# A change to a kernel

A Trainium2 kernel in raw Bass. Each change is traced through the code before it is run; then its result is given, and at the end why.

## The inputs

From the reference program:

~~~python
kernel_name = 'mk_cond_seq_d4_seqx_r8_6bc75e'
~~~

The reference program's inputs, by name, type and shape:

~~~text
x: float32 [16, 128, 128]
cond_1024: float32 [16, 128]
mask_BxSxSx11_ik0: int32 [16, 128, 128, 11]
mask_Bx1xSxS_ff0: float32 [16, 1, 128, 128]
L0_cond_ln_g: float32 [128]
L0_cond_ln_b: float32 [128]
L0_cond_Wg: float32 [128, 128]
L0_cond_bg: float32 [128]
L0_cond_Wb: float32 [128, 128]
L0_cond_bb: float32 [128]
L0_cond_Wqkv: float32 [384, 128]
L0_cond_bqkv: float32 [384]
L0_cond_Wp: float32 [128, 128]
L0_cond_bp: float32 [128]
L0_cond_W1: float32 [512, 128]
L0_cond_b1: float32 [512]
L0_cond_W2: float32 [128, 512]
L0_cond_b2: float32 [128]
L1_cond_W_self: float32 [128, 256]
L1_cond_b_self: float32 [128]
L1_cond_w_bias: float32 [11]
L1_cond_b_bias: float32 []
L1_cond_Wq: float32 [2, 128, 128]
L1_cond_bq: float32 [2, 128]
L1_cond_Wk: float32 [2, 128, 128]
L1_cond_bk: float32 [2, 128]
L1_cond_Wout: float32 [2, 16, 8, 128]
L1_cond_bout: float32 [2, 128]
L2_cond_ln_w: float32 [128]
L2_cond_ln_b: float32 [128]
L2_cond_cond_w: float32 [128, 256]
L2_cond_cond_b: float32 [256]
L2_cond_proj_in_w: float32 [128, 4096]
L2_cond_attn_proj_w: float32 [1024, 128]
L2_cond_attn_proj_b: float32 [128]
L2_cond_ff_proj_w: float32 [512, 128]
L2_cond_ff_proj_b: float32 [128]
L3_cond_w_proj: float32 [256, 128]
L3_cond_b_proj: float32 [256]
L3_cond_rms_weight: float32 [128]
~~~

## The kernel

This version passes the check below. Parts that the changes do not touch are left out, as marked.

~~~python
from contextlib import ExitStack
import concourse.bass as bass
from concourse import mybir
F32 = mybir.dt.float32
F32R = mybir.dt.float32r
BF16 = mybir.dt.bfloat16
I32 = mybir.dt.int32
ALU = mybir.AluOpType
ACT = mybir.ActivationFunctionType
AX = mybir.AxisListType.X
NB, S, D = 16, 128, 128
P = 128
H0, HD0 = 16, 8
G = 4
NC0 = H0 // G
NG, NL = 20, 11
HC = 6
NC1 = 3
H1P = HC * NC1
GM = 4
GN = S // GM
H2, HD2, ROT = 16, 64, 32
FF = 4 * D
W2P = 3 * H2 * HD2 // NB
EPS = 1e-5
NEG = -9000000000000000.0
BIG_ROUND = 12582912.0
def columns(*pieces):
    at, out = 0, {}
    for name, width in pieces:
        out[name] = (at, at + width)
        at += width
    return out, at
W0_COLS, W0_N = columns(("q", NC0 * P), ("k", NC0 * P), ("v", D))
W1_COLS, W1_N = columns(("wp0", D), ("self", D), ("q", 2 * D), ("k", 2 * D), ("out", 2 * H1P * HD0))
WC_COLS, WC_N = columns(("gb", 2 * D), ("self_q", D), ("sb", 2 * D), ("proj", 2 * D))
ROW_COLS, ROW_N = columns(("gb0", 2 * D), ("ln_g0", D), ("ln_b0", D), ("cond_b", 2 * D), ("ln_w2", D),
                          ("ln_b2", D), ("b_proj", 2 * D), ("rms_w", D))
BC_COLS, BC_N = columns(("bv0", D), ("bp0", D), ("b_self", D), ("bout", 2 * D), ("attn_b", D), ("ff_b", D),
                        ("w_bias", NL), ("b_bias", 1))
COL_COLS, COL_N = columns(("bq1", 2), ("bk1", 2), ("part_q", 1), ("part_k", 1))
CST_COLS, CST_N = columns(("ident", P), ("bd_k", H0 * NG), ("bd_v", NC1 * HC * HD0), ("cos", ROT), ("sin", ROT), ("sel4", NC0), ("sel8", H2 // 2))
def need(engine, sem, value):
    if isinstance(value, int) and value <= 0:
        return
    engine.wait_ge(sem, value)
def slots(engine, slot, first, last, total):
    for t in range(first):
        slot(t, t % 2)
    with engine.Fori(first // 2, last // 2) as i:
        for u in range(2):
            slot(2 * i + u, u)
    for t in range(last, total):
        slot(t, t % 2)
def one(b):
    return slice(b, b + 1) if isinstance(b, int) else bass.ds(b, 1)
def live(b):
    return not isinstance(b, int) or 0 <= b < NB
def build(nc, x, cond_t, cond_r, w0, bias_qk0, w1, wc, rows, bc, cols, cst_d, adj, w2, attn_w, ff_w, mask, mask_t, out,
          upto=3, dump=None):
    ctx = ExitStack()
    with ctx:
        def sb(name, shape, dt=F32, where=ctx):
            return where.enter_context(nc.sbuf_tensor(name, shape, dt))
        def sem(name):
            return ctx.enter_context(nc.semaphore(name))
        bank = [ctx.enter_context(nc.psum_tensor(f"bank{i}", [P, 512], F32)) for i in range(8)]
        X = sb("X", [P, NB, D])
        bc_sb = sb("bc_sb", [P, BC_N])
        cols_sb = sb("cols_sb", [P, COL_N])
        cst_sb = sb("cst_sb", [P, CST_N])
        carrier = sb("carrier", [P, 1])
        identB = sb("identB", [P, P], BF16)
        sel0 = sb("sel0", [P, NC0, P], BF16)
        eps_c = sb("eps_c", [P, 1])
        neg_half = sb("neg_half", [P, NB])
        AB0T = sb("AB0T", [P, 2, NB])
        AB2T = sb("AB2T", [P, 2, NB])
        w1_sb = sb("w1_sb", [P, W1_N])
        w2h = sb("w2h", [P, 3 * H2 * HD2], F32R)
        w2l = sb("w2l", [P, 3 * H2 * HD2], F32R)
        w_ff = sb("w_ff", [P, 2 * FF])
        w_at = sb("w_at", [P, H2 * HD2 // P, D])
        w_fo = sb("w_fo", [P, FF // P, D])
        def bcv(name):
            a, b = BC_COLS[name]
            return bc_sb[:, a:b]
        def cst(name):
            a, b = CST_COLS[name]
            return cst_sb[:, a:b]
        ident = cst("ident")
        early = ExitStack()
        l0 = early
        AB0 = sb("AB0", [P, NB, 2 * D], F32, l0)
        w0_sb = sb("w0_sb", [P, W0_N], F32, l0)
        bqk_raw = sb("bqk_raw", [NC0, 2 * P], F32, l0)
        bqk_part = sb("bqk_part", [NC0, 3, 2 * P], BF16, l0)
        bqk_rest = sb("bqk_rest", [NC0, 2, 2 * P], F32, l0)
        bqk = sb("bqk", [3 * NC0, 2 * P], BF16, l0)
        sel12 = sb("sel12", [3 * NC0, NC0, S], BF16, l0)
        mean0 = sb("mean0", [P, NB, 2], F32, l0)
        rstd0 = sb("rstd0", [P, NB], F32, l0)
        xn = sb("xn", [P, D], F32, l0)
        ut = sb("ut", [P, D], F32, l0)
        rnd = sb("rnd", [P, 2, NC0 * P], F32R, l0)
        pack = sb("pack", [P, 2, 2, NC0, S], F32R, l0)
        V0 = sb("V0", [P, 2, H0, HD0 + 1], F32, l0)
        m0 = sb("m0", [P, G, NC0], F32, l0)
        nm0 = sb("nm0", [P, P], BF16, l0)
        mT0 = sb("mT0", [P, S], BF16, l0)
        P0 = sb("P0", [P, 2, G * S], F32, l0)
        rc0 = sb("rc0", [P, H0], F32, l0)
        at0 = sb("at0", [P, D], F32, l0)
        at0T = sb("at0T", [P, D], F32, l0)
        xb0 = sb("xb0", [P, D], F32, l0)
        h1 = sb("h1", [P, 2, D], F32, l0)
        st0 = sb("st0", [P, 6], F32, l0)
        mv0 = sb("mv0", [P, 2, 2], F32, l0)
        ve0 = sb("ve0", [P, 1], F32, l0)
        rs0 = sb("rs0", [P, 2, 1], F32, l0)
        hb0 = sb("hb0", [P, 2, D], F32, l0)
        tn0 = sb("tn0", [P, D], F32, l0)
        l1 = early
        QP1 = sb("QP1", [P, NB, D], F32, l1)
        adj0 = sb("adj0", [P, NB, NG * NL], I32, l1)
        adj1 = sb("adj1", [GM * NG, NB, GN * NL], I32, l1)
        labF0 = sb("labF0", [P, NG * NL], F32, l1)
        labF1 = sb("labF1", [GM * NG, GN * NL], F32, l1)
        lab0 = sb("lab0", [P, NG * NL], F32, l1)
        lab1 = sb("lab1", [GM * NG, GN * NL], F32, l1)
        cnt0 = sb("cnt0", [P, NB, NG], F32, l1)
        cnt1 = sb("cnt1", [GM * NG, NB, GN], F32, l1)
        vb0 = sb("vb0", [P, NB, NG], F32, l1)
        vb1 = sb("vb1", [GM * NG, NB, GN], F32, l1)
        w2raw = sb("w2raw", [P, 3 * H2 * HD2], F32, early)
        raw = ExitStack()
        siluT = sb("siluT", [P, NB], F32, raw)
        cabs = sb("cabs", [NB, D], F32, raw)
        wabs = sb("wabs", [P, 2 * D], F32, raw)
        onesP = sb("onesP", [P, P], F32, raw)
        sb2 = sb("sb2", [NB, 2 * D], F32, raw)
        R2 = sb("R2", [NB, 2 * D], F32, raw)
        R3 = sb("R3", [NB, 2 * D], F32, raw)
# ... lines 144 to 166 left out
        qT1 = sb("qT1", [P, 2, 2, S], F32, l1)
        kbd = sb("kbd", [P, 2, 2, H0 * NG], F32, l1)
        VW = sb("VW", [HC * NG, 2, 2, H1P, HD0 + 1], F32, l1)
        aff = sb("aff", [P, 2, H0 * NG], F32, l1)
        mx1 = sb("mx1", [P, 2, H0], F32, l1)
        ex1 = sb("ex1", [P, 2, H1P * NG], F32, l1)
        exT = sb("exT", [HC * NG, 2, NC1 * S], F32, l1)
        rc1 = sb("rc1", [P, 2, H0], F32, l1)
        on1 = sb("on1", [P, 2, D], F32, l1)
        sum1 = sb("sum1", [P, 3, D], F32, l1)
# ... lines 177 to 218 left out
        scr0 = nc.dram_tensor("scr0", (NB, 2 * D), F32, kind="Internal").ap()
        scr3 = nc.dram_tensor("scr3", (NB, 2 * D), F32, kind="Internal").ap()
        scr1 = nc.dram_tensor("scr1", (NB, D), F32, kind="Internal").ap()
        def w1c(name):
            a, b = W1_COLS[name]
            return w1_sb[:, a:b]
        def row(name):
            a, b = ROW_COLS[name]
            return rows_sb[:, a:b]
        def w0c(name):
            a, b = W0_COLS[name]
            return w0_sb[:, a:b]
        def wcc(name):
            a, b = WC_COLS[name]
            return wc_sb[:, a:b]
        d_x = [sem(f"d_x{n}") for n in range(4)]
        d_cond, d_w0, d_bc, d_w1 = sem("d_cond"), sem("d_w0"), sem("d_bc"), sem("d_w1")
        d_scr0, d_ab0, d_bqk = sem("d_scr0"), sem("d_ab0"), sem("d_bqk")
        s_const = sem("s_const")
        s_idr = sem("s_idr")
        s_gb0, s_R0, s_R0T, s_AB0T = sem("s_gb0"), sem("s_R0"), sem("s_R0T"), sem("s_AB0T")
# ... lines 240 to 252 left out
        a_u = sem("a_u")
        a_qk = sem("a_qk")
        a_v = sem("a_v")
        a_rnd = sem("a_rnd")
# ... lines 257 to 425 left out
        def _(pe):
# ... lines 427 to 450 left out
            pe.wait_ge(d_bqk, 48)
            pe.wait_ge(s_const, 7)
            pe.wait_ge(s_idr, 1)
            pe.wait_ge(s_AB0T, 1)
            def l0_slot(t, u):
                g, f, e = t, t - 1, t - 2
                front, att, end = live(g), live(f), live(e)
                v = 1 - u
                def scores(r):
                    rows_r = slice(32 * r, 32 * r + 32)
                    if r == 0:
                        need(pe, a_pack, 2 * f + 2)
                        need(pe, a_P, NC0 * f)
                    if r == 3:
                        need(pe, a_max, NC0 * f + 1)
                    for c in range(NC0):
                        last = pe.matmul(bank[3 + r % 3][:, c * S:(c + 1) * S], pack[rows_r, v, 0, c, :],
                                         pack[rows_r, v, 1, c, :], start=True, stop=True)
                    last.then_inc(a_S, 1)
                def scores_t(r):
                    rows_r = slice(32 * r, 32 * r + 32)
                    if r == 0:
                        need(pe, a_mTs, f + 1)
                    if r == 3:
                        need(pe, a_P, NC0 * f + 1)
                    for c in range(NC0):
                        dst = bank[3 + (r + 1) % 3][:, c * S:(c + 1) * S]
                        pe.matmul(dst, pack[rows_r, v, 1, c, :], pack[rows_r, v, 0, c, :], start=True, stop=False)
                        last = pe.matmul(dst, sel0[32 * r:32 * r + 8, c, :], mT0[32 * r:32 * r + 8, :],
                                         start=False, stop=True)
                    last.then_inc(a_ST, 1)
                def values(r):
                    need(pe, a_P, NC0 * f + r + 1)
                    if r == 0:
                        need(pe, a_V, f + 1)
                        need(pe, a_at, f)
                    for c in range(NC0):
                        h = G * c + r
                        last = pe.matmul(bank[6][:, h * (HD0 + 1):(h + 1) * (HD0 + 1)],
                                         P0[:, r % 2, c * S:(c + 1) * S], V0[:, v, h, :], start=True, stop=True)
                    last.then_inc(a_PV, 1)
                def project(n, name):
                    need(pe, a_pack, 2 * g - 1 + n)
                    pe.matmul(bank[1 + n][:, :], bqk[:, n * P:(n + 1) * P],
                              sel12[:, :, :].rearrange("p c s -> p (c s)"), start=True, stop=False)
                    for c in range(NC0):
                        last = pe.matmul(bank[1 + n][:, c * S:(c + 1) * S], w0c(name)[:, c * P:(c + 1) * P],
                                         ut[:, :], start=False, stop=(c == NC0 - 1))
                    last.then_inc(a_qk, 1)
                if att:
                    scores(0)
                    scores(1)
                if front:
                    need(pe, a_xn, g + 1)
                    need(pe, a_h1, g - 2)
                    pe.transpose(bank[0][:, 0:S], xn[:, :], ident).then_inc(a_xnT, 1)
                if att:
                    scores(2)
                if end:
                    need(pe, a_at, e + 1)
                    need(pe, a_mTs, e + 1)
                    pe.transpose(bank[7][:, 256:384], at0[:, :], ident).then_inc(a_atT, 1)
                if front:
                    need(pe, a_u, g + 1)
                    project(0, "q")
                if end:
                    need(pe, a_atS, e + 1)
                    pe.matmul(bank[0][:, 256:384], at0T[:, :], w1_sb[:, W1_COLS["wp0"][0]:W1_COLS["wp0"][1]],
                              start=True, stop=True).then_inc(a_o, 1)
                if att:
                    scores(3)
                if front:
                    need(pe, a_mTs, g - 1)
                    pe.matmul(bank[7][:, 0:D], ut[:, :], w0c("v"), start=True, stop=True).then_inc(a_v, 1)
                    project(1, "k")
                if att:
                    need(pe, a_nm, 2 * f + 2)
                    need(pe, a_V, min(g + 1, NB) if isinstance(g, int) else g + 1)
                    pe.matmul(bank[7][:, 128:256], nm0[:, :], identB[:, :], start=True, stop=True)\
                        .then_inc(a_mT, 1)
                    scores_t(0)
                    scores_t(1)
                    values(0)
                    scores_t(2)
                    values(1)
                    scores_t(3)
                    values(2)
                    values(3)
            pe.wait_ge(d_w1, 16)
            for n in range(16):
                pe.matmul(bank[1][:, :], bqk[:, 0:P], sel12[:, :, :].rearrange("p c s -> p (c s)"), start=True, stop=True)
            slots(pe, l0_slot, 4, NB - 2, NB + 2)
            if upto < 1:
                return
            pe.wait_ge(g_bc, 4)
            for n in range(NB // GM):
                last = pe.transpose(bank[1][:, n * GM * NG:(n + 1) * GM * NG],
                                    vb1[:, GM * n:GM * (n + 1), :].rearrange("p a c -> p (a c)"),
                                    ident[0:GM * NG, 0:GM * NG])
            last.then_inc(g_bcT, 1)
            pe.wait_ge(g_bc, 5)
            pe.wait_ge(a_h1, NB)
            def l1_slot(t, u):
                f, a = t, t - 1
                front, att = live(f), live(a)
                v = 1 - u
                if att:
                    for d in range(2):
                        need(pe, b_qs, 2 * a + 2)
                        need(pe, b_kbd, 2 * a + 2)
                        need(pe, b_aff, 2 * a - 1 + d)
                        pe.matmul(bank[3 + d][:, 0:H0 * NG], qT1[:, v, d, :], kbd[:, v, d, :], start=True,
                                  stop=True).then_inc(b_S, 1)
                if front:
                    need(pe, b_xs, f + 1)
                    need(pe, b_sTs, 2 * f)
                    pe.transpose(bank[0][:, 0:S], xs[:, :], ident).then_inc(b_xT, 1)
                    need(pe, b_xTs, f + 1)
                    pe.matmul(bank[0][:, 128:256], xT1[:, :], w1c("self"), start=True, stop=True).then_inc(b_sf, 1)
                if att:
                    weighted(0, a, v)
                if front:
                    need(pe, b_self, f + 1)
                    pe.transpose(bank[0][:, 256:384], selfTok[:, u, :], ident).then_inc(b_sT, 1)
# ... lines 575 to 615 left out
            def l2_slot(t, u):
                g, f, a = t, t - 1, t - 2
                lead, front, att = live(g), live(f), live(a)
                v = 1 - u
                def project(j):
                    n = 8 * f + j
                    if j == 0:
                        need(pe, c_ul, f + 1)
                    if j == 0:
                        need(pe, c_gel, f)
                    elif j == 1:
                        need(pe, c_ff, f)
                    elif j <= 5:
                        need(pe, c_cp, 4 * f + j - 1)
                    else:
                        need(pe, c_V, 2 * f + j - 5)
                    dst = bank[1 + j % 2]
                    if j < 6:
                        c0 = (0, 1024, 512, 1536, 2048, 2560)[j]
                        cs = slice(c0, c0 + 512)
                        pe.matmul(dst[:, :], uTh[:, v, :], w2h[:, cs], start=True, stop=False)
                        pe.matmul(dst[:, :], uTh[:, v, :], w2l[:, cs], start=False, stop=False)
                        last = pe.matmul(dst[:, :], uTl[:, v, :], w2h[:, cs], start=False, stop=True)
                    else:
                        c0 = FF if j == 6 else 0
                        for c in range(FF // P):
                            last = pe.matmul(dst[:, c * S:(c + 1) * S], w_ff[:, c0 + c * P:c0 + (c + 1) * P],
                                             uT2[:, v, :], start=True, stop=True)
                    last.then_inc(c_pj, 1)
                def turn(j):
                    need(pe, c_rot, 4 * f + j + 1)
                    if j == 0:
                        need(pe, c_OTs, 2 * (f - 1))
                    else:
                        need(pe, c_Ts, 4 * f + j)
                    for c in range(4):
                        last = pe.transpose(bank[3][:, c * S:(c + 1) * S], qkt[:, j % 2, c * P:(c + 1) * P], ident)
                    last.then_inc(c_T, 1)
                def rough(r):
                    h0, c0 = 64 * (r % 2), 4 * (r // 2)
                    need(pe, c_B, 4 * f + 2 * (r // 2) + 2)
                    need(pe, c_jk, 16 * f + 4 * r)
                    for c in range(4):
                        last = pe.matmul(bank[7][:, c * S:(c + 1) * S], qkB[h0:h0 + 64, 0, c0 + c, :],
                                         qkB[h0:h0 + 64, 1, c0 + c, :], start=True, stop=True)
                    last.then_inc(c_G, 1)
                def scores_t(r):
                    h0, c0 = 64 * (r % 2), 4 * (r // 2)
                    need(pe, c_SM, 4 * a + r - 1)
                    if r == 0:
                        need(pe, c_mTs, a + 1)
                    for c in range(4):
                        dst = bank[4 + r % 2][:, c * S:(c + 1) * S]
                        pe.matmul(dst, qkT[h0:h0 + 64, u, 1, c0 + c, :], qkT[h0:h0 + 64, u, 0, c0 + c, :],
                                  start=True, stop=False)
                        last = pe.matmul(dst, sel2[h0:h0 + 24, c0 + c, :], mT2[h0:h0 + 24, :],
                                         start=False, stop=True)
                    last.then_inc(c_ST, 1)
                def values(r):
                    half, c0 = r % 2, 4 * (r // 2)
                    need(pe, c_P, 4 * a + r + 1)
                    need(pe, c_O, 4 * a + r)
                    if r == 0:
                        need(pe, c_V, 2 * a + 2)
                        need(pe, c_x3, a)
                    for c in range(4):
                        last = pe.matmul(bank[6][:, c * (HD2 + 1):(c + 1) * (HD2 + 1)],
                                         P2[:, r % 2, c * S:(c + 1) * S], V2[:, u, 2 * (c0 + c) + half, :],
                                         start=True, stop=True)
                    last.then_inc(c_PV, 1)
                if att:
                    scores_t(0)
                if front:
                    project(0)
                    project(1)
                if att:
                    scores_t(1)
                    values(0)
                if front:
                    project(2)
                    turn(0)
                if att:
                    scores_t(2)
                    values(1)
                if front:
                    project(3)
                    turn(1)
                if att:
# ... lines 704 to 709 left out
                if front:
                    project(4)
                    turn(2)
                    rough(0)
                    project(5)
                if att:
                    values(3)
                if front:
                    rough(1)
                    turn(3)
                    project(6)
                    rough(2)
                    project(7)
                    rough(3)
                if att:
# ... lines 725 to 739 left out
                if att:
                    need(pe, c_OTs, 2 * a + 2)
                    need(pe, c_ff, a + 1)
                    for c in range(FF // P):
                        pe.matmul(bank[6][:, 384:512], ffT[:, u, c, :], w_fo[:, c, :], start=(c == 0), stop=False)
                    for c in range(HC2):
                        last = pe.matmul(bank[6][:, 384:512], OT2[:, c, :], w_at[:, c, :], start=False,
                                         stop=(c == HC2 - 1))
                    last.then_inc(c_o, 1)
            slots(pe, l2_slot, 4, NB, NB + 2)
        @block.vector
        def _(dve):
# ... lines 752 to 787 left out
            def step(instruction):
                k = next(steps)
                instruction.then_inc(s_q, 1)
                dve.wait_ge(s_q, k)
# ... lines 792 to 824 left out
            def input_of(n):
                need(dve, a_xnT, n)
                dve.tensor_scalar(xn[:, :], X[:, n, :], mean0[:, n, 0:1], rstd0[:, one(n)],
                                  ALU.subtract, ALU.mult).then_inc(a_xn, 1)
            def l0_slot(t, u):
                g, f, e, z = t, t - 1, t - 2, t - 3
                v = 1 - u
                def maxima(r):
                    need(dve, a_S, NC0 * f + r + 1)
                    if r == 0:
                        need(dve, a_nm, 2 * f)
                    dve.tensor_reduce(m0[:, r, :], bank[3 + r % 3][:, :].rearrange("p (c k) -> p c k", c=NC0),
                                      AX, ALU.max).then_inc(a_max, 1)
                def packed(n):
                    need(dve, a_rnd, 2 * g + 1 + n)
                    need(dve, a_ST, NC0 * (g - 1))
                    dve.tensor_tensor(pack[:, u, n, :, :].rearrange("p c s -> p (c s)"), bank[1 + n][:, :],
                                      rnd[:, n, :], ALU.subtract).then_inc(a_pack, 1)
# ... lines 843 to 847 left out
                    need(dve, a_x1, z)
                    dve.scalar_tensor_tensor(out=tn0[:, :], in0=h1[:, v, :], scalar=mv0[:, v, 0:1],
                                             in1=AB0[:, z, 0:D], op0=ALU.subtract, op1=ALU.mult).then_inc(a_tn, 1)
                if live(f):
                    maxima(2)
                if live(e):
                    need(dve, a_o, e + 1)
                    need(dve, a_xb, e + 1)
                    need(dve, a_x1, e - 1)
                    need(dve, a_hb, e - 1)
                    dve.tensor_tensor(h1[:, u, :], bank[0][:, 256:384], xb0[:, :], ALU.add).then_inc(a_h1, 1)
                if live(f):
                    maxima(3)
                if live(z):
                    need(dve, a_tn, z + 1)
                    need(dve, a_hb, z + 1)
                    dve.scalar_tensor_tensor(out=X[:, z, :], in0=tn0[:, :], scalar=rs0[:, v, :],
                                             in1=hb0[:, v, :], op0=ALU.mult, op1=ALU.add).then_inc(a_x1, 1)
                if live(f):
                    need(dve, a_max, NC0 * f + NC0)
                    need(dve, a_mT, f)
                    cols0 = nm0[:, :].rearrange("p (r c) -> p r c", r=G)
                    dve.tensor_scalar(cols0[:, :, 0:NC0], m0[:, :, :], -1.0, None, ALU.mult).then_inc(a_nm, 1)
                    need(dve, a_nm, 2 * f + 1)
                    dve.scalar_tensor_tensor(out=cols0[:, :, NC0:2 * NC0], in0=m0[:, :, :], scalar=-1.0,
                                             in1=cols0[:, :, 0:NC0], op0=ALU.mult, op1=ALU.subtract)\
                        .then_inc(a_nm, 1)
                if live(g):
                    need(dve, a_v, g + 1)
                    need(dve, a_PV, NC0 * (g - 1))
                    dve.tensor_tensor(V0[:, u, :, 0:HD0], bank[7][:, 0:D].rearrange("p (h d) -> p h d", h=H0),
                                      bcv("bv0").rearrange("p (h d) -> p h d", h=H0), ALU.add).then_inc(a_V, 1)
                    packed(0)
                if live(e):
                    need(dve, a_h1, e + 1)
                    dve.bn_stats(st0[:, :], h1[:, u, :]).then_inc(a_bn, 1)
                if live(g):
                    packed(1)
                if live(e):
                    need(dve, a_bn, 2 * e + 1)
                    need(dve, a_rs, e - 1)
                    dve.memset(carrier[:, :], 0.0)
                    dve.bn_aggr(mv0[:, u, :], st0[:, :]).then_inc(a_bn, 1)
                if live(f):
                    for n, (flt, lab, cnt, vb) in enumerate(((labF0, lab0, cnt0, vb0), (labF1, lab1, cnt1, vb1))):
                        need(dve, g_flt, 2 * f + 1 + n)
                        dve.tensor_reduce(cnt[:, f, :], flt[:, :].rearrange("p (m l) -> p m l", l=NL),
                                          AX, ALU.add).then_inc(g_cnt, 1)
                        need(dve, g_lab, 2 * f + 1 + n)
                        dve.tensor_reduce(vb[:, f, :], lab[:, :].rearrange("p (m l) -> p m l", l=NL),
                                          AX, ALU.add).then_inc(g_vb, 1)
                if live(g + 1):
                    input_of(g + 1)
                if live(f):
                    need(dve, a_PV, NC0 * f + NC0)
                    O = bank[6][:, 0:H0 * (HD0 + 1)].rearrange("p (h d) -> p h d", h=H0)
                    dve.reciprocal(rc0[:, :], O[:, :, HD0]).then_inc(a_rc, 1)
                    need(dve, a_rc, f + 1)
                    need(dve, a_atT, f)
                    dve.scalar_tensor_tensor(out=at0[:, :].rearrange("p (h d) -> p h d", h=H0), in0=O[:, :, 0:HD0],
                                             scalar=1.0 / D ** 0.5,
                                             in1=rc0[:, :].unsqueeze(2).to_broadcast([P, H0, HD0]),
                                             op0=ALU.mult, op1=ALU.mult).then_inc(a_at, 1)
            dve.wait_ge(d_ab0, 16)
            dve.wait_ge(s_const, 7)
            input_of(0)
            slots(dve, l0_slot, 4, NB - 2, NB + 3)
            if upto < 1:
                return
            dve.wait_ge(g_cnt, 2 * NB)
            dve.wait_ge(g_vb, 2 * NB)
            for cnt, vb in ((cnt0, vb0), (cnt1, vb1)):
                dve.tensor_scalar(cnt[:, :, :], cnt[:, :, :], 0.0, NEG, ALU.is_le, ALU.mult).then_inc(g_bc, 1)
            dve.wait_ge(g_bc, 2)
            bias1 = bcv("b_bias")
            dve.scalar_tensor_tensor(out=Bc[:, :, 0, :], in0=vb0[:, :, :], scalar=bias1, in1=cnt0[:, :, :],
                                     op0=ALU.add, op1=ALU.add).then_inc(g_bc, 1)
            dve.scalar_tensor_tensor(out=vb1[:, :, :], in0=vb1[:, :, :], scalar=bias1[0:GM * NG, :],
                                     in1=cnt1[:, :, :], op0=ALU.add, op1=ALU.add).then_inc(g_bc, 1)
            dve.wait_ge(g_bcT, 1)
            dve.tensor_copy(Bc[:, :, 1, :], bank[1][:, 0:NB * NG].rearrange("p (b m) -> p b m", m=NG))\
                .then_inc(g_bc, 1)
            dve.tensor_tensor(bout1[:, :], bcv("bout")[:, 0:D], bcv("bout")[:, D:2 * D], ALU.add).then_inc(g_bc, 1)
            dve.wait_ge(g_bc, 6)
            dve.wait_ge(a_x1, NB)
            dve.wait_ge(d_qp, 16)
            dve.wait_ge(g_pad, 3)
            def l1_slot(t, u):
                f, a = t, t - 1
                front, att = live(f), live(a)
                v = 1 - u
                def affinity(d):
                    need(dve, b_S, 2 * a + 1 + d)
                    need(dve, b_sub, 2 * a - 1 + d)
                    dve.scalar_tensor_tensor(
                        out=aff[:, d, :].rearrange("p (h m) -> p h m", m=NG),
                        in0=bank[3 + d][:, 0:H0 * NG].rearrange("p (h m) -> p h m", m=NG), scalar=1.0 / HD0 ** 0.5,
                        in1=Bc[:, a, d, :].unsqueeze(1).to_broadcast([P, H0, NG]), op0=ALU.mult, op1=ALU.add)\
                        .then_inc(b_aff, 1)
                    need(dve, b_aff, 2 * a + 1 + d)
                    dve.tensor_reduce(mx1[:, d, :], aff[:, d, :].rearrange("p (h m) -> p h m", m=NG), AX,
                                      ALU.max).then_inc(b_mx, 1)
                def normalised(d):
                    O = bank[7][:, NC1 * d * HC * (HD0 + 1):(NC1 * d * HC + H0) * (HD0 + 1)]\
                        .rearrange("p (h d) -> p h d", h=H0)
                    need(dve, b_PV, 2 * a + 1 + d)
                    dve.reciprocal(rc1[:, d, :], O[:, :, HD0]).then_inc(b_rc, 1)
                    need(dve, b_rc, 2 * a + 1 + d)
                    need(dve, b_sum, 3 * a)
                    dve.tensor_tensor(on1[:, d, :].rearrange("p (h d) -> p h d", h=H0), O[:, :, 0:HD0],
                                      rc1[:, d, :].unsqueeze(2).to_broadcast([P, H0, HD0]), ALU.mult)\
                        .then_inc(b_on, 1)
                if front:
# ... lines 961 to 980 left out
                if front:
                    need(dve, b_kv, f + 1)
                    need(dve, b_S, 2 * (f - 1))
                    for d in range(2):
                        c0 = COL_COLS["bk1"][0] + d
                        dve.scalar_tensor_tensor(
                            out=kbd[:, u, d, :].rearrange("p (h m) -> p h m", m=NG),
                            in0=bank[2][:, 288 + NG * d:288 + NG * (d + 1)].unsqueeze(1)
                            .to_broadcast([P, H0, NG]), scalar=cols_sb[:, c0:c0 + 1],
                            in1=cst("bd_k").rearrange("p (h m) -> p h m", m=NG), op0=ALU.add, op1=ALU.mult)\
                            .then_inc(b_kbd, 1)
# ... lines 992 to 1019 left out
            def l2_slot(t, u):
# ... lines 1021 to 1023 left out
                def masked(r):
                    need(dve, c_ST, 4 * a + r + 1)
                    need(dve, c_PV, 4 * a + r - 1)
                    dve.tensor_tensor(P2[:, r % 2, :].rearrange("p (h q) -> p h q", h=G),
                                      bank[4 + r % 2][:, :].rearrange("p (h q) -> p h q", h=G),
                                      maskT[:, one(a), :].to_broadcast([P, G, S]), ALU.add).then_inc(c_SM, 1)
                def normalised(r):
                    half, c0 = r % 2, 4 * (r // 2)
                    O = bank[6][:, 0:G * (HD2 + 1)].rearrange("p (h d) -> p h d", h=G)
                    need(dve, c_PV, 4 * a + r + 1)
                    dve.reciprocal(rc2[:, r % 2, :], O[:, :, HD2]).then_inc(c_rc, 1)
                    need(dve, c_rc, 4 * a + r + 1)
                    need(dve, c_OT, 2 * a)
                    dve.tensor_tensor(O2[:, c0:c0 + G, half, :], O[:, :, 0:HD2],
                                      rc2[:, r % 2, :].unsqueeze(2).to_broadcast([P, G, HD2]), ALU.mult)\
                        .then_inc(c_O, 1)
                def rotate(j):
# ... lines 1041 to 1051 left out
                    last.then_inc(c_rope, 1)
                def rounded(j):
                    need(dve, c_Ts, 4 * f + j + 1)
                    need(dve, c_G, 4 * f)
                    dve.tensor_copy(qkB[:, j % 2, 4 * (j // 2):4 * (j // 2) + 4, :],
                                    qkT[:, v, j % 2, 4 * (j // 2):4 * (j // 2) + 4, :]).then_inc(c_B, 1)
# ... lines 1058 to 1084 left out
                if front:
                    rotate(2)
                    rounded(0)
                if att:
                    masked(2)
                    normalised(1)
                if front:
                    rotate(3)
                    rounded(1)
                if lead:
                    dve.bn_stats(st2[:, :], X[:, g, :]).then_inc(c_bn, 1)
# ... lines 1096 to 1109 left out
                if front:
                    need(dve, c_jk, 16 * f)
                    dve.tensor_copy(mask_b[:, :], maskN[:, f, :]).then_inc(c_mk, 1)
                    rounded(2)
                    maxima(0)
                if att:
                    normalised(3)
                if front:
                    maxima(1)
                    rounded(3)
                if lead:
                    need(dve, c_u, 2 * g + 2)
# ... lines 1122 to 1159 left out
        def _(act):
# ... lines 1161 to 1165 left out
            act.activation(identB[:, :], ident, ACT.Copy).then_inc(s_idr, 1)
            act.wait_ge(s_R0T, 1)
            act.activation(AB0T[:, :, :], bank[6][:, 0:2 * NB].rearrange("p (n b) -> p n b", n=2), ACT.Copy)\
                .then_inc(s_AB0T, 1)
            act.wait_ge(s_AB0T, 1)
            def l0_slot(t, u):
                g, f, e = t, t - 1, t - 2
                def exps(r):
                    need(act, a_ST, NC0 * f + r + 1)
                    need(act, a_PV, NC0 * f + r - 1)
                    act.activation(P0[:, r % 2, :], bank[3 + (r + 1) % 3][:, :], ACT.Exp).then_inc(a_P, 1)
                def rounded(n):
                    need(act, a_qk, 2 * g + 1 + n)
                    need(act, a_pack, 2 * g - 1 + n)
                    c0 = COL_COLS[("part_q", "part_k")[n]][0]
                    act.activation(rnd[:, n, :], bank[1 + n][:, :], ACT.Copy, scale=cols_sb[:, c0:c0 + 1])\
                        .then_inc(a_rnd, 1)
                if live(g):
                    need(act, a_xnT, g + 1)
                    need(act, a_v, g)
                    need(act, a_qk, 2 * g)
                    act.activation(ut[:, :], bank[0][:, 0:S], ACT.Identity, bias=AB0T[:, 1, one(g)],
                                   scale=AB0T[:, 0, one(g)]).then_inc(a_u, 1)
                if live(e):
                    need(act, a_atT, e + 1)
                    need(act, a_o, e)
                    act.activation(at0T[:, :], bank[7][:, 256:384], ACT.Copy).then_inc(a_atS, 1)
                if live(f):
                    if isinstance(f, int) and f == 0:
                        act.wait_ge(d_adj, 16 * (NB // GM) * (GM + 1))
                    need(act, g_cnt, 2 * f)
                    need(act, g_lab, 2 * f)
                    act.activation(labF0[:, :], adj0[:, f, :], ACT.Copy).then_inc(g_flt, 1)
                    act.activation(labF1[:, :], adj1[:, f, :], ACT.Copy).then_inc(g_flt, 1)
                if live(g):
                    rounded(0)
                    rounded(1)
                if live(f):
                    need(act, a_mT, f + 1)
                    need(act, a_ST, NC0 * f)
                    act.activation(mT0[:, :], bank[7][:, 128:256], ACT.Copy).then_inc(a_mTs, 1)
                    exps(0)
                    exps(1)
                    exps(2)
                    exps(3)
            slots(act, l0_slot, 4, NB - 2, NB + 2)
            if upto < 1:
                return
            def l1_slot(t, u):
                f, a = t, t - 1
                front, att = live(f), live(a)
                def exps(d):
                    need(act, b_sub, 2 * a + 1 + d)
                    need(act, b_eT, 2 * a - 1 + d)
                    act.activation(ex1[:, d, 0:H0 * NG], aff[:, d, :], ACT.Exp).then_inc(b_ex, 1)
                def exps_t(d):
                    need(act, b_eT, 2 * a + 1 + d)
                    need(act, b_PV, 2 * a - 1 + d)
                    act.activation(exT[:, d, :], bank[5 + d][0:HC * NG, 0:NC1 * S], ACT.Copy).then_inc(b_eTs, 1)
                if front:
                    need(act, b_xT, f + 1)
                    need(act, b_sf, f)
                    act.activation(xT1[:, :], bank[0][:, 0:S], ACT.Copy).then_inc(b_xTs, 1)
                if att:
                    exps(0)
                    exps_t(0)
                if front:
                    need(act, b_sT, f + 1)
                    need(act, b_q, f)
                    act.activation(selfT[:, :], bank[0][:, 256:384], ACT.Copy).then_inc(b_sTs, 1)
                    act.activation(selfR[:, :, :],
                                   bank[0][:, 256:256 + NG].unsqueeze(1).to_broadcast([P, HC, NG]), ACT.Copy)\
                        .then_inc(b_sTs, 1)
                if att:
                    exps(1)
                if front:
                    need(act, b_q, f + 1)
                    need(act, b_S, 2 * (f - 1))
                    for d in range(2):
                        c0 = COL_COLS["bq1"][0] + d
                        act.activation(qT1[:, u, d, :], bank[1][:, d * S:(d + 1) * S], ACT.Identity,
                                       bias=cols_sb[:, c0:c0 + 1]).then_inc(b_qs, 1)
                if att:
                    exps_t(1)
# ... lines 1250 to 1258 left out
            def l2_slot(t, u):
# ... lines 1260 to 1262 left out
                def exps(r):
                    need(act, c_SM, 4 * a + r + 1)
                    act.activation(P2[:, r % 2, :], P2[:, r % 2, :], ACT.Exp).then_inc(c_P, 1)
                def taken(j):
                    need(act, c_pj, 8 * f + j + 1)
                    need(act, c_T, 4 * f + j - 1)
                    act.activation(qkt[:, j % 2, :], bank[1 + j % 2][:, :], ACT.Copy, scale=HD2 ** -0.5)\
                        .then_inc(c_cp, 1)
                def turned(j):
                    need(act, c_T, 4 * f + j + 1)
                    need(act, c_ST, 4 * (f - 1))
                    act.activation(qkT[:, v, j % 2, 4 * (j // 2):4 * (j // 2) + 4, :],
                                   bank[3][:, :].rearrange("p (c s) -> p c s", s=S), ACT.Copy).then_inc(c_Ts, 1)
                def val(n):
                    need(act, c_pj, 8 * f + 5 + n)
                    need(act, c_PV, 4 * (f - 1))
                    act.activation(V2[:, v, 8 * n:8 * n + 8, 0:HD2],
                                   bank[1 + n][:, :].rearrange("p (h d) -> p h d", d=HD2), ACT.Copy).then_inc(c_V, 1)
# ... lines 1281 to 1297 left out
                if lead:
                    need(act, c_xT, g + 1)
                    need(act, c_pj, 8 * (g - 1))
                    need(act, c_ul, g - 1)
                    act.activation(uT2[:, u, :], bank[0][:, 0:S], ACT.Identity, bias=AB2T[:, 1, one(g)],
                                   scale=AB2T[:, 0, one(g)]).then_inc(c_u, 1)
                    act.activation(uTh[:, u, :], bank[0][:, 0:S], ACT.Identity, bias=AB2T[:, 1, one(g)],
                                   scale=AB2T[:, 0, one(g)]).then_inc(c_u, 1)
                if front:
                    turned(2)
                    val(0)
                    val(1)
                    turned(3)
                    need(act, c_pj, 8 * f + 7)
                    need(act, c_ff, f)
                    act.activation(gel[:, :, :].rearrange("p c s -> p (c s)"), bank[1][:, :], ACT.Gelu,
                                   scale=2.0 ** 0.5 / 1.41421).then_inc(c_gel, 1)
                if att:
                    for n in range(2):
                        need(act, c_OT, 2 * a + n + 1)
                        need(act, c_o, a)
                        act.activation(OT2[:, 4 * n:4 * n + 4, :], bank[3][:, :].rearrange("p (c s) -> p c s", s=S),
                                       ACT.Copy).then_inc(c_OTs, 1)
                if front:
                    need(act, c_mT, f + 1)
                    need(act, c_ST, 4 * f)
                    act.activation(mT2[:, :], bank[0][:, 128:256], ACT.Copy).then_inc(c_mTs, 1)
                if att:
                    need(act, c_x3, a + 1)
                    need(act, c_ss, a)
                    act.activation(sq3[:, :], x3[:, :], ACT.Square).then_inc(c_sq, 1)
            slots(act, l2_slot, 4, NB, NB + 2)
        @block.gpsimd
        def _(pool):
            pool.memset(onesP[:, :], 1.0).then_inc(s_one, 1)
            pool.memset(eps_c[:, :], EPS).then_inc(s_const, 1)
            pool.memset(neg_half[:, :], -0.5).then_inc(s_const, 1)
            pool.memset(nm0[:, :], 0.0).then_inc(s_const, 1)
            pool.memset(V0[:, 0, :, HD0], 1.0).then_inc(s_const, 1)
            pool.memset(V0[:, 1, :, HD0], 1.0).then_inc(s_const, 1)
            pool.wait_ge(s_const, 5)
            pool.wait_ge(s_mean0, NB)
            pool.tensor_tensor(rstd0[:, :], mean0[:, :, 1], eps_c[:, :].to_broadcast([P, NB]), ALU.add)\
                .then_inc(s_ve, 1)
            pool.wait_ge(s_ve, 1)
            pool.tensor_tensor(rstd0[:, :], rstd0[:, :], neg_half[:, :], ALU.pow).then_inc(s_rstd0, 1)
            pool.wait_ge(d_bc, 48)
            pool.tensor_copy(sel12[:, :, :], cst("sel4")[0:3 * NC0, :].unsqueeze(2).to_broadcast([3 * NC0, NC0, S]))\
                .then_inc(s_const, 1)
            pool.tensor_copy(sel0[:, :, :], cst("sel4").unsqueeze(2).to_broadcast([P, NC0, P]))\
                .then_inc(s_const, 1)
            pool.wait_ge(d_ab0, 16)
            w_lab = bcv("w_bias")
            def l0_slot(t, u):
                f, e = t - 1, t - 2
                if live(e):
                    need(pool, a_h1, e)
                    pool.tensor_tensor(xb0[:, :], X[:, e, :], bcv("bp0"), ALU.add).then_inc(a_xb, 1)
                if live(f):
                    for n, (flt, lab, parts, m) in enumerate(((labF0, lab0, P, NG), (labF1, lab1, GM * NG, GN))):
                        need(pool, g_flt, 2 * f + 1 + n)
                        need(pool, g_vb, 2 * f - 1 + n)
                        pool.tensor_tensor(lab[:, :].rearrange("p (m l) -> p m l", l=NL),
                                           flt[:, :].rearrange("p (m l) -> p m l", l=NL),
                                           w_lab[0:parts, :].unsqueeze(1).to_broadcast([parts, m, NL]),
                                           ALU.mult).then_inc(g_lab, 1)
                if live(e):
                    need(pool, a_bn, 2 * e + 2)
                    pool.tensor_tensor(ve0[:, :], mv0[:, u, 1:2], eps_c[:, :], ALU.add).then_inc(a_ve, 1)
                    need(pool, a_ve, e + 1)
                    need(pool, a_x1, e - 1)
                    pool.tensor_tensor(rs0[:, u, :], ve0[:, :], neg_half[:, 0:1], ALU.pow).then_inc(a_rs, 1)
                    pool.tensor_tensor(hb0[:, u, :], h1[:, u, :], AB0[:, e, D:2 * D], ALU.add).then_inc(a_hb, 1)
            slots(pool, l0_slot, 4, NB - 2, NB + 2)
            if upto < 1:
                return
            pool.wait_ge(a_x1, NB)
            pool.memset(ex1[:, :, H0 * NG:H1P * NG], 0.0).then_inc(g_pad, 1)
            for n in range(2):
                pool.tensor_copy(VW[:, n, :, :, HD0],
                                 cst("bd_v")[0:HC * NG, :].rearrange("p (h d) -> p h d", d=HD0)[:, :, 0].unsqueeze(1)
                                 .to_broadcast([HC * NG, 2, H1P])).then_inc(g_pad, 1)
            def l1_slot(t, u):
                a = t - 1
                if live(a):
                    for d in range(2):
                        need(pool, b_mx, 2 * a + 1 + d)
                        need(pool, b_ex, 2 * a - 1 + d)
                        pool.tensor_tensor(aff[:, d, :].rearrange("p (h m) -> p h m", m=NG),
                                           aff[:, d, :].rearrange("p (h m) -> p h m", m=NG),
                                           mx1[:, d, :].unsqueeze(2).to_broadcast([P, H0, NG]), ALU.subtract)\
                            .then_inc(b_sub, 1)
                if live(t):
# ... lines 1391 to 1405 left out
                def rotated(j):
                    need(pool, c_rope, 8 * f + 2 * j + 2)
                    pool.tensor_tensor(qkt[:, j % 2, :].rearrange("p (h d) -> p h d", d=HD2)[:, :, 0:ROT],
                                       rcos[:, :, :], rsin[:, :, :], ALU.add).then_inc(c_rot, 1)
# ... lines 1410 to 1428 left out
def bf16_rounded(table):
    import numpy as np
    bits = table.astype(np.float32).view(np.uint32)
    return ((bits + 0x7FFF + (bits >> 16 & 1)) & 0xFFFF0000).astype(np.uint32).view(np.float32)
def laid_out(inputs):
    import numpy as np
    g = {k: np.ascontiguousarray(v) for k, v in inputs.items()}
    def per_head(t):
        return np.ascontiguousarray(g["L0_cond_Wqkv"].reshape(H0, HD0, 3, D)[:, :, t]), \
            np.ascontiguousarray(g["L0_cond_bqkv"].reshape(H0, HD0, 3)[:, :, t])
    def packed(w):
        return np.repeat(w.reshape(H0, 1, HD0, -1), 4, axis=1).reshape(H0 * 4 * HD0, -1)
    (wq, bq), (wk, bk), (wv, bv) = (per_head(t) for t in range(3))
    w0 = np.concatenate([packed(wq).T, packed(wk).T, wv.reshape(D, D).T], axis=1)
    bias_qk0 = np.concatenate([packed(bq[..., None]).reshape(NC0, P), packed(bk[..., None]).reshape(NC0, P)], axis=1)
    w_self = g["L1_cond_W_self"]
    wout = g["L1_cond_Wout"].reshape(2, D, D)
    pad = np.zeros((2, (H1P - H0) * HD0, D), np.float32)
    wout = np.concatenate([wout, pad], axis=1)
    w1 = np.concatenate([g["L0_cond_Wp"].T, w_self[:, :D].T, g["L1_cond_Wq"][0].T, g["L1_cond_Wq"][1].T,
# ... lines 1449 to 1459 left out
    cols = np.stack([*g["L1_cond_bq"], *g["L1_cond_bk"], part_q, part_k], axis=1)
    bd_k = (np.arange(P)[:, None] // HD0 == np.arange(H0 * NG)[None] // NG).astype(np.float32)
    bd_v = (np.arange(P)[:, None] // NG == np.arange(HC * HD0)[None] // HD0).astype(np.float32)
    inv_freq = np.float32(1.0) / np.float32(10000.0) ** (np.arange(0, ROT, 2, dtype=np.float32) / np.float32(ROT))
    freqs = np.arange(S, dtype=np.float32)[:, None] * inv_freq[None]
    cos, sin = bf16_rounded(np.cos(freqs)), bf16_rounded(np.sin(freqs))
    cst = np.concatenate([np.eye(P, dtype=np.float32), bd_k, np.tile(bd_v, (1, NC1)), cos, cos, -sin, sin,
# ... lines 1467 to 1476 left out
def kernel(**inputs):
    import numpy as np
    import concourse.bacc as bacc
    from concourse.bass_utils import run_bass_kernel_spmd
    nc = bacc.Bacc("TRN2", target_bir_lowering=False, num_devices=1)
    arrays, args = {}, {}
    for name, a in laid_out(inputs).items():
        a = np.ascontiguousarray(a)
        arrays[f"in_{name}"] = a
        args[name] = nc.dram_tensor(f"in_{name}", a.shape, mybir.dt.from_np(a.dtype), kind="ExternalInput").ap()
    args["out"] = nc.dram_tensor("out_0", (NB, S, D), F32, kind="ExternalOutput").ap()
# ... lines 1488 to 1491 left out
~~~

## The check

Each version is built for the chip and then run in the instruction-level simulator with its race detector on. The run must end, and the outputs must be finite and agree with the reference within bounds. A version can fail by a data race, a semaphore race, a deadlock, NaN or inf, wrong values, a read of memory that it has not written, or a refusal by the build. The simulator fills memory that was never written with NaN and refuses most reads of bytes that still belong to an earlier tile.

## Change 1, to the kernel above

~~~diff
--- before.py
+++ after.py
@@ -11,6 +11,7 @@
 NB, S, D = 16, 128, 128
 P = 128
 H0, HD0 = 16, 8
+VW0 = 32
 G = 4
 NC0 = H0 // G
 NG, NL = 20, 11
@@ -104,7 +105,7 @@
         ut = sb("ut", [P, D], F32, l0)
         rnd = sb("rnd", [P, 2, NC0 * P], F32R, l0)
         pack = sb("pack", [P, 2, 2, NC0, S], F32R, l0)
-        V0 = sb("V0", [P, 2, H0, HD0 + 1], F32, l0)
+        V0 = sb("V0", [P, 2, H0, VW0], F32, l0)
         m0 = sb("m0", [P, G, NC0], F32, l0)
         nm0 = sb("nm0", [P, P], BF16, l0)
         mT0 = sb("mT0", [P, S], BF16, l0)
@@ -486,17 +487,18 @@
                         need(pe, a_at, f)
                     for c in range(NC0):
                         h = G * c + r
-                        last = pe.matmul(bank[6][:, h * (HD0 + 1):(h + 1) * (HD0 + 1)],
+                        last = pe.matmul(bank[6][:, h * VW0:(h + 1) * VW0],
                                          P0[:, r % 2, c * S:(c + 1) * S], V0[:, v, h, :], start=True, stop=True)
                     last.then_inc(a_PV, 1)
-                def project(n, name):
+                def bias(n):
                     need(pe, a_pack, 2 * g - 1 + n)
                     pe.matmul(bank[1 + n][:, :], bqk[:, n * P:(n + 1) * P],
                               sel12[:, :, :].rearrange("p c s -> p (c s)"), start=True, stop=False)
-                    for c in range(NC0):
-                        last = pe.matmul(bank[1 + n][:, c * S:(c + 1) * S], w0c(name)[:, c * P:(c + 1) * P],
-                                         ut[:, :], start=False, stop=(c == NC0 - 1))
-                    last.then_inc(a_qk, 1)
+                def project(n, c):
+                    last = pe.matmul(bank[1 + n][:, c * S:(c + 1) * S], w0c("qk"[n])[:, c * P:(c + 1) * P],
+                                     ut[:, :], start=False, stop=(c == NC0 - 1))
+                    if c == NC0 - 1:
+                        last.then_inc(a_qk, 1)
                 if att:
                     scores(0)
                     scores(1)
@@ -512,29 +514,43 @@
                     pe.transpose(bank[7][:, 256:384], at0[:, :], ident).then_inc(a_atT, 1)
                 if front:
                     need(pe, a_u, g + 1)
-                    project(0, "q")
+                    bias(0)
+                if att:
+                    scores(3)
                 if end:
                     need(pe, a_atS, e + 1)
                     pe.matmul(bank[0][:, 256:384], at0T[:, :], w1_sb[:, W1_COLS["wp0"][0]:W1_COLS["wp0"][1]],
                               start=True, stop=True).then_inc(a_o, 1)
-                if att:
-                    scores(3)
                 if front:
                     need(pe, a_mTs, g - 1)
                     pe.matmul(bank[7][:, 0:D], ut[:, :], w0c("v"), start=True, stop=True).then_inc(a_v, 1)
-                    project(1, "k")
+                    for c in range(NC0):
+                        project(0, c)
                 if att:
                     need(pe, a_nm, 2 * f + 2)
                     need(pe, a_V, min(g + 1, NB) if isinstance(g, int) else g + 1)
                     pe.matmul(bank[7][:, 128:256], nm0[:, :], identB[:, :], start=True, stop=True)\
                         .then_inc(a_mT, 1)
+                if front:
+                    bias(1)
+                    project(1, 0)
+                if att:
                     scores_t(0)
                     scores_t(1)
                     values(0)
+                if front:
+                    project(1, 1)
+                if att:
                     scores_t(2)
                     values(1)
+                if front:
+                    project(1, 2)
+                if att:
                     scores_t(3)
                     values(2)
+                if front:
+                    project(1, 3)
+                if att:
                     values(3)
             pe.wait_ge(d_w1, 16)
             for n in range(16):
@@ -900,7 +916,7 @@
                     input_of(g + 1)
                 if live(f):
                     need(dve, a_PV, NC0 * f + NC0)
-                    O = bank[6][:, 0:H0 * (HD0 + 1)].rearrange("p (h d) -> p h d", h=H0)
+                    O = bank[6][:, 0:H0 * VW0].rearrange("p (h d) -> p h d", h=H0)
                     dve.reciprocal(rc0[:, :], O[:, :, HD0]).then_inc(a_rc, 1)
                     need(dve, a_rc, f + 1)
                     need(dve, a_atT, f)
@@ -1333,8 +1349,9 @@
             pool.memset(eps_c[:, :], EPS).then_inc(s_const, 1)
             pool.memset(neg_half[:, :], -0.5).then_inc(s_const, 1)
             pool.memset(nm0[:, :], 0.0).then_inc(s_const, 1)
-            pool.memset(V0[:, 0, :, HD0], 1.0).then_inc(s_const, 1)
-            pool.memset(V0[:, 1, :, HD0], 1.0).then_inc(s_const, 1)
+            for n in range(2):
+                pool.memset(V0[:, n, :, HD0], 1.0)
+                pool.memset(V0[:, n, :, HD0 + 1:VW0], 0.0).then_inc(s_const, 1)
             pool.wait_ge(s_const, 5)
             pool.wait_ge(s_mean0, NB)
             pool.tensor_tensor(rstd0[:, :], mean0[:, :, 1], eps_c[:, :].to_broadcast([P, NB]), ALU.add)\
~~~

### Trace

1. Hunks in order.
 - `VW0 = 32` is a new constant.
 - `V0` becomes `[P, 2, H0, VW0]`: 2·16·32·4 = 4096 B per partition against 1152, a growth of 2944 B.
 - `values` writes 32-wide head slots of `bank[6]`.
 - PE `project(n, name)` is split into `bias(n)` (wait on `a_pack`, start=True matmul on `bank[1+n]`) and `project(n, c)`, which increments `a_qk` only at c = 3.
 - The PE slot is reordered: `scores(3)` comes earlier, the output projection and `project(0, c)` later. `bias(1)` and `project(1, 0..3)` are spread among `scores_t` and `values`.
 - The DVE view `O` uses `VW0`.
 - Pool sets the ones column and zeroes columns 9..31 of `V0`.
 - The ACT program has no hunk.

2. Bank 6 bounds. Heads run h = 0..15, so the last slice is 480:512, exactly the 512 fp32 of a bank. The `O` view splits 512 by 16 into 32 columns, with the sum still at index `HD0` = 8. `V0[:, v, h, :]` is 32 wide, matching the destination. Shapes agree.

3. Who writes the new `V0` bytes? Columns 0..7 come from DVE (`V0[:, u, :, 0:HD0]`), column 8 from the first Pool memset and 9..31 from the second. The name `VW0` is defined at module level before use. The count on `s_const` is eps, neg_half, nm0 and two from the loop, which makes 5, as `pool.wait_ge(s_const, 5)` asks; `sel12` and `sel0` bring 7. The column-8 memset has no increment of its own. It covers the same partitions as the incremented memset behind it, and each Q7 core takes its share of instructions in turn, so the second's completion on every core follows the first. The column ranges are disjoint from DVE's.

4. Does interleaving break accumulation? The Trainium skill's PSUM page says a start clears the written bits of the 2 KiB bank and quadrants it touches. The open group in bank 1 sees `scores(3)` in bank 3, the output projection in bank 0 and the V product in bank 7 before it closes. The open group in bank 2 sees only banks 3, 4, 5 and 6. No start lands in an open group's bank.

5. Moved waits. `bias(0)` keeps `need(pe, a_pack, 2 * g - 1)`. The wait on `a_u` g+1 stands before it, so `ut` is covered for the later `project(0, c)` and the V product. `bias(1)` keeps `a_pack` 2g. `scores(3)` keeps `a_max` 4f+1, and the output projection keeps `a_atS`. No wait was dropped.

6. Can ACT still meet its waits, now that `a_qk` for k is raised late? In ACT's slot the order is `ut`, `at0T`, the two labF copies, `rounded(0)`, `rounded(1)`, then `need(act, a_mT, f + 1)`, the `mT0` copy with `.then_inc(a_mTs, 1)`, and `exps(0..3)`. `rounded(1)` waits for `need(act, a_qk, 2 * g + 1 + n)`, i.e. 2g+2.

7. Trip t = 0 (g = 0, f = -1, e = -2). Only `front` is live on PE. It issues `bias(0)`, V, `project(0, 0..3)` giving `a_qk` = 1, then `bias(1)` and all four `project(1, c)`, giving `a_qk` = 2. ACT's `rounded(0)` needs 1 and `rounded(1)` needs 2, so both pass; DVE packs both and `a_pack` = 2. DVE then writes xn for g = 1. Nothing stops here.

8. Trip t = 1 (g = 1, f = 0, e = -1).
 - PE: `scores(0)` needs `a_pack` 2, which is met. The transpose of xn, `scores(2)` and `bias(0)` (`a_u` 2, `a_pack` 1) follow. `scores(3)` needs `a_max` 1; the DVE lines around the first maxima are partly left out.
 - Taking those as met, the V product raises `a_v` to 2 and `project(0, 3)` raises `a_qk` to 3.
 - ACT's `rounded(0)` needs `a_qk` 3 and `a_pack` 1, so it runs and raises `a_rnd` to 3. `rounded(1)` then needs `a_qk` 4.
 - PE goes on: the mT product needs `a_nm` 2 and `a_V` 2, both from DVE, and raises `a_mT` to 1. `bias(1)` needs `a_pack` 2, and `project(1, 0)` has c = 0, so there is no increment. Next `scores_t(0)` runs `need(pe, a_mTs, f + 1)`, i.e. 1.

9. Who can raise `a_mTs` to 1? Only the `mT0` copy on ACT, behind `rounded(1)`. Who can raise `a_qk` to 4? Only `project(1, 3)` on PE, behind `scores_t(0)`, three more `scores_t` and `values(0..2)`. PE holds for ACT and ACT holds for PE. Each issues from one stream in program order; TensorE's weight pull-ahead does not move a matmul past a semaphore wait, and the skill describes ScalarE's queue as strict FIFO. Both `l0_slot` bodies are printed whole on these two engines, with no other increment of either semaphore.

10. Was the cycle absent before? Yes. The removed `project(1, "k")` stood before the mT product, so `a_qk` reached 4 without any attention step of that trip. The new order also makes `values(2)` wait on `a_P` 3, from `exps(2)`, again behind `rounded(1)`: a second edge of the same cycle.

11. DVE gives no escape. Its `packed(1)` needs `a_rnd` 4 from the blocked `rounded(1)`, so it stalls as well. Pool's label work does not feed PE or ACT here.

12. Remaining places. The SBUF total cannot be formed, since many allocations are left out, and 2.9 KiB is small. Operands stay fp32 with unit inner step and legal for their engines.

13. Weighing. The widened V layout, the accumulation groups and the initial values all hold. The PE/ACT cycle at the second trip is certain on every schedule and precedes the first read of the new `V0` columns. The forecast is a hang: PE at `scores_t(0)` on `a_mTs` 1, ACT at `rounded(1)` on `a_qk` 4.

Verdict before the run: it deadlocks (chance of passing: 2 in 100).

### Result

The version deadlocked.

~~~text
DeadlockException: Deadlock detected!
simulate(): machine quiescent with 45 timeline(s) still parked — deadlock:
  core 0 I-106: parked on SemWait { wait: SyncWait { sync_type: semaphore, id: 203, ant_name: Some("b_x2"), wait_mode: sem_ge_imm, wait_value: Some(16), wait_reg: None }, receive_overhead_ns: 0 }
  core 0 I-226: parked on SemWait { wait: SyncWait { sync_type: semaphore, id: 153, ant_name: Some("a_mTs"), wait_mode: sem_ge_imm, wait_value: Some(1), wait_reg: None }, receive_overhead_ns: 29 }
  core 0 I-243
~~~

## Trying a fix

Steps 8 to 10 found it: I-226, waiting for `a_mTs` 1, matches `scores_t(0)`; I-106 on `b_x2` 16 is likely a downstream waiter, and I-243 is cut. ACT's `rounded(1)` must follow `exps(3)`, which keeps the interleaved k projection.

~~~diff
--- before.py
+++ after.py
@@ -1216,5 +1216,4 @@
                 if live(g):
                     rounded(0)
-                    rounded(1)
                 if live(f):
                     need(act, a_mT, f + 1)
@@ -1225,4 +1224,6 @@
                     exps(2)
                     exps(3)
+                if live(g):
+                    rounded(1)
             slots(act, l0_slot, 4, NB - 2, NB + 2)
             if upto < 1:
~~~

`exps(0..3)` need only `scores_t(0..3)` and `values(0..1)`, all ahead of `project(1, 3)`, so `a_qk` reaches 2g+2 and `rounded(1)` runs. DVE's `packed(1)` stalls longer, but nothing PE or ACT needs before then lies behind it. Counts and waits stay, and allocation evidently fits since simulation began. The remaining risk is the memset of column `HD0` without its own increment, or a fault in left-out lines; passing is likely. Chance of passing: 86 in 100.

The patched version passed the check.

The pass confirms that the cycle is gone; the patched version was not run on a chip. The patch cures the fault and keeps the change. "must follow `exps(3)`" is too strong: `values(2)` needs `a_P` 4f + 3, so following `exps(2)` would be enough. On DVE, `bn_aggr`, the count reductions and `input_of(g + 1)` queue behind `packed(1)`, which the change itself makes late by putting `project(1, 3)` after `values(2)`. Moving `packed(1)` alone would not remove the cycle, since ACT's `rounded(1)` would still stand ahead of the `mT0` copy.

## Why change 1 failed

The rule comes from the code: a wait must not stand ahead of work that its own increment depends on. Before change 1, `project(1, "k")` stood before the mT product, so the increment for `rounded(1)` depended on nothing behind that wait. The Trainium skill's strict FIFO on ScalarE and in-order matmuls mean that a chip would hang too.

The trace in hindsight. The forecast was right. Step 9 decided it, from the values worked out in step 8: `a_qk` stays at 3 against 4 and `a_mTs` at 0 against 1.

Two details are false, and neither touches the verdict. Step 10 says that `a_qk` reached 4 "without any attention step of that trip", but `scores(0)` to `scores(3)` stood before `project(1, "k")`; what did not stand before it were the mT product, `scores_t` and `values`. Step 12 says that operands stay fp32 with unit inner step, but `bqk` and `sel12` in `bias` are BF16, and the views `V0[:, n, :, HD0]` and `O[:, :, HD0]` step 32 elements.

Step 8 rested on left-out DVE lines around the first maxima, with "Taking those as met". The park on `a_mTs` at 1, very likely `scores_t(0)`, shows that PE did get that far. Step 12 left the SBUF total open; the program reached simulation, so the build did not refuse it for space. The trace named no separate second fault, and the patched version showed none; step 10's `values(2)` edge belongs to the same cycle and went with the repair. That wait on `a_P` is older than the change, which only put `project(1, 3)` behind it.

To carry over. When an increment is moved behind other work on one engine, list every wait now ahead of it. Then check, beginning with the first trip where both pipeline stages are live, that no other in-order stream waits for that increment, directly or through a further engine, before feeding those waits.
